# A change to a kernel

A Trainium2 kernel in raw Bass. Each change is traced through the code before it is run; then its result is given, and at the end why.

## The inputs

From the reference program:

~~~python
kernel_name = 'mk_hybrid_d1_jaxref_r8_1bf10c'
~~~

The reference program's inputs, by name, type and shape:

~~~text
L0_attn_a_x: float32 [4, 1024, 128]
L0_attn_a_W_kv: float32 [128, 32]
L0_attn_a_g_kv: float32 [32]
L0_attn_a_W_kdec: float32 [32, 128]
L0_attn_a_W_vdec: float32 [32, 128]
L0_attn_a_W_q: float32 [128, 64]
L0_attn_a_W_qdec: float32 [64, 128]
L0_attn_a_W_krope: float32 [128, 512]
L0_attn_a_W_qrope: float32 [64, 512]
L0_attn_a_W_o: float32 [128, 128]
L0_attn_b_time_decay: float32 [128]
L0_attn_b_time_first: float32 [128]
L0_attn_b_time_mix: float32 [128]
L0_attn_b_Wk: float32 [128, 128]
L0_attn_b_Wv: float32 [128, 128]
L0_attn_b_Wr: float32 [128, 128]
L0_attn_b_Wo: float32 [128, 128]
L0_ffn_W1: float32 [512, 128]
L0_ffn_b1: float32 [512]
L0_ffn_W2: float32 [128, 512]
L0_ffn_b2: float32 [128]
~~~

## The kernel

This version passes the check below. Parts that the changes do not touch are left out, as marked.

~~~python
import numpy as np
import concourse.bass as bass
from concourse import mybir
from contextlib import ExitStack
F32 = mybir.dt.float32
F32R = mybir.dt.float32r
BF16 = mybir.dt.bfloat16
ALU = mybir.AluOpType
ACT = mybir.ActivationFunctionType
AX = mybir.AxisListType
P = 128
B, T, C = 4, 1024, 128
NB = T // P
H = 512
NHEAD, HD, ROPE = 16, 8, 32
QR, KVR = 64, 32
G, HG = 4, 4
SCALE = float(1.0 / np.sqrt(np.float32(HD + ROPE)))
RMS_EPS, LN_EPS = 1e-6, 1e-5
NEVER = -3.0e38
NTERM = 3 * (HD + ROPE)
MROW = NTERM
VW = 32
ARING = 3
PRING = 8
STEPS = [(1, j) for j in range(NB)] + [(0, j) for j in range(NB // 2)]
NSTEP = len(STEPS)
PIECES = ([(h, i, 1) for h in range(HG) for i in range(NB // 2, NB)]
          + [(h, i, 0) for h in range(HG) for i in range(NB)])
NEED_FIRST_HALF = HG * NB // 2
NPIECE = len(PIECES)
SHARE = [8, 5, 5, 5, 5, 4, 3, 3, 4, 4, 2, 0]
LAST_SHARE = max(t for t in range(NSTEP) if SHARE[t])
assert sum(SHARE) == NPIECE and NPIECE % ARING == 0
UNITS = [("q", 1), ("k", 1), ("q", 0), ("k", 0)]
UNIT_STEP = {1: 0, 2: 1, 3: 2, 4: 3}
NDMA = 12
FF = 4 * C
NF = FF // P
NCH = 4
CHUNKS = B * T // H
PER_BATCH = T // H
NUNIT = 3 * CHUNKS
K_CLAMP, K_EPS = 60.0, 1e-16
BY_ACT = 1
NFIRST, NCONST, NLOAD = 6, 6, 10 + NF
SETUP = 4
TURN_AT = (6, 8)
def pieces_at(t):
    start = sum(SHARE[:t])
    return list(range(start, start + SHARE[t]))
def misc_uses(g, last):
    at = {t: [] for t in range(NSTEP)}
    rope_on = not (last and g >= 2)
    if rope_on:
        for t, u in UNIT_STEP.items():
            at[t].append(("rope", u))
    if g > 0:
        at[2].append(("turn", 0))
    at[10].append(("turn", 1))
    if g == 1 and not last:
        at[5].append(("xT", 0))
        at[6].append(("xT", 1))
        at[7].append(("kv", 0))
        at[8].append(("qT", 0))
        at[9].append(("qT", 1))
        at[10].append(("kvT", 0))
        at[11].append(("kvT", 1))
    if g == 2 and not last:
        at[5] += [("qc", 0), ("qc", 1)]
        at[6] += [("kc", 0), ("kc", 1)]
        at[7].append(("v", 0))
        at[8].append(("v", 1))
    if not (last and g == 3):
        at[11].append(("max", 0))
    return at
class Count:
    def __init__(self, keys, start, per, b):
        self.at = {}
        n = list(start)
        for use, key in enumerate(keys):
            bank = use % 2
            n[bank] += 1
            self.at[key] = (bank, b * per[bank] + n[bank])
        self.end = tuple(n)
    def __call__(self, *key):
        return self.at[key]
def build_program(nc, x, W_kv, g_kv, W_kdec, W_vdec, W_q, W_qdec, W_krope, W_qrope, W_o, time_decay, time_first, time_mix,
                  Wk, Wv, Wr, Wo, W1, b1, W2, b2, tables, out):
    with ExitStack() as ctx:
        def sb(name, shape, dt=F32):
            return ctx.enter_context(nc.sbuf_tensor(name, shape, dt))
        def sem(name):
            return ctx.enter_context(nc.semaphore(name))
        def view(base, at, *shape):
            size = int(np.prod(shape))
            flat = base[:] if len(base.shape) == 2 else base[:].rearrange("p a b -> p (a b)" if len(base.shape) == 3
                                                                          else "p a b c -> p (a b c)")
            part = flat[:, at:at + size]
            if len(shape) == 1:
                return part
            if len(shape) == 2:
                return part.rearrange("p (a b) -> p a b", a=shape[0])
            return part.rearrange("p (a b c) -> p a b c", a=shape[0], b=shape[1])
        table = sb("table", [P, 2 * T])
        ident = sb("ident", [P, P])
# ... lines 107 to 165 left out
        b1_col = sb("b1_col", [P, NF])
# ... lines 167 to 182 left out
        hid = view(probs, 0, NF, H)
        hid_hi = view(qs[0], 0, 2, NF, H)
        hid_lo = view(ks[0], 0, 2, NF, H)
        yT = view(oT, 0, H)
# ... lines 187 to 193 left out
        def bank(name):
            return ctx.enter_context(nc.psum_tensor(name, [P, H], F32))
# ... lines 196 to 199 left out
        t_ps = [a_ps[1], a_ps[2]]
        u_ps = [b_ps[0], b_ps[1], a_ps[0], acc]
        y_ps, z_ps = misc
        first_in = sem("first_in")
# ... lines 204 to 221 left out
        rope_split = sem("rope_split")
        half_in = [sem(f"half{i}_in") for i in range(2)]
        a_full = sem("a_full")
        max_done = sem("max_done")
# ... lines 226 to 229 left out
        probs_ready = sem("probs_ready")
        pv_done = sem("pv_done")
        acc_out = sem("acc_out")
        rsum_ready = sem("rsum_ready")
        loads = sem("loads")
        ones_ready = sem("ones_ready")
        edge_ready = sem("edge_ready")
        abs_sum = sem("abs_sum")
        abs_total = sem("abs_total")
        tern = sem("tern")
        turned = sem("turned")
        w_ready = sem("w_ready")
        col_step = sem("col_step")
        unmix_ready = sem("unmix_ready")
        stat_step = sem("stat_step")
        rs_ready = sem("rs_ready")
        shift_ready = sem("shift_ready")
        xh_ready = sem("xh_ready")
        t_full = sem("t_full")
        t_read = sem("t_read")
        lo_ready = sem("lo_ready")
        u_full = sem("u_full")
        gelu_done = sem("gelu_done")
        hi_ready = sem("hi_ready")
        act_hi = sem("act_hi")
        hid_split = sem("hid_split")
        last_split = sem("last_split")
        y_full = sem("y_full")
        y_read = sem("y_read")
        z_full = sem("z_full")
        added = sem("added")
        kmin_done = sem("kmin_done")
        exp_done = sem("exp_done")
        sig_done = sem("sig_done")
        wk_now = sem("wk_now")
        wkv_now = sem("wkv_now")
        edge_moved = sem("edge_moved")
        sums_moved = sem("sums_moved")
        kv_done = sem("kv_done")
        scanned = sem("scanned")
        pool_step = sem("pool_step")
        wk_ready = sem("wk_ready")
        rec_ready = sem("rec_ready")
        stored = sem("stored")
        x_rows = x.rearrange("b (i p) c -> p (b i) c", p=P)
        out_rows = out.rearrange("b (i p) c -> p (b i) c", p=P)
        def lin(b, per, c):
            return b * per + c
        def after(b, g, per, k):
            return b * (G * per) + (g * per + k + 1)
        def nxt(b, g, by):
            return (b + 1, g + by - G) if g + by >= G else (b, g + by)
        def first(b, g=0):
            return isinstance(b, int) and b == 0 and g == 0
        prep_keys = [("xT", 0), ("xT", 1), ("kv", 0), ("qT", 0), ("qT", 1), ("kvT", 0), ("kvT", 1),
                     ("qc", 0), ("qc", 1), ("kc", 0), ("kc", 1), ("v", 0), ("v", 1)]
        pro_work = (prep_keys[:5] + [("rope", 0), ("rope", 1)] + prep_keys[5:7] + [("rope", 2), ("rope", 3)] + prep_keys[7:])
        pro_keys = ([(*k, 0) for k in pro_work] + [("rope", u, 1) for u in range(4)] + [("max", 0, 0)])
        prologue = Count(pro_keys, (0, 0), (0, 0), 0)
        def body_keys(last):
            keys = [(*k, g) for g in range(G) for ks_ in misc_uses(g, last).values() for k in ks_]
            return keys + [("turn_end", 0, 0), ("hT", 0, 0), ("hT", 1, 0), ("wo", 0, 0), ("wo", 1, 0)]
        n_body = len(body_keys(False))
        def body_count(b, last):
            return Count(body_keys(last), prologue.end, ((n_body + 1) // 2, n_body // 2), b)
        def split(eng, b, g, u):
            n = after(b, g, 4, u)
            if isinstance(b, int) and n <= 4:
                eng.wait_ge(first_split, n)
            else:
                eng.wait_ge(rope_split, n - 4)
        def full(eng, use):
            eng.wait_ge(misc_full[use[0]], use[1])
            return misc[use[0]]
        def read(eng, use):
            eng.wait_ge(misc_read[use[0]], use[1])
        finals = body_count(B - 1, True)
        def high_ready(eng, n, f):
            if f < NF - BY_ACT:
                eng.wait_ge(hi_ready, (NF - BY_ACT) * n + f + 1)
            else:
                eng.wait_ge(act_hi, BY_ACT * n + f - (NF - BY_ACT) + 1)
        def split_done(eng, n, f):
            if f < NF - 1:
                eng.wait_ge(hid_split, (NF - 1) * n + f + 1)
            else:
                eng.wait_ge(last_split, n + 1)
        def phase(u):
            return u // CHUNKS
        def is_ff(u):
            return 0 <= u < NUNIT and phase(u) != 1
        def is_rwkv(u):
            return 0 <= u < NUNIT and phase(u) == 1
        def ff_before(u):
            return min(u, CHUNKS) + max(u - 2 * CHUNKS, 0)
        def rw_before(u):
            return min(max(u - CHUNKS, 0), CHUNKS)
        def banks_before(u):
            return NF * ff_before(u) + 3 * rw_before(u)
        block = ctx.enter_context(nc.Block())
        @block.tensor
        def _(pe):
            def take(use):
                bank, n = use
                if not (isinstance(n, int) and n == 1):
                    pe.wait_ge(misc_read[bank], n - 1)
                return misc[bank]
            def give(ins, use):
                ins.then_inc(misc_full[use[0]], 1)
            def prep(bn, name, k, use, count, g):
                ps = take(use)
                cols = slice(k * H, (k + 1) * H)
                if name == "xT":
                    pe.wait_ge(ln_step, lin(bn, 4, 4))
                    for i in range(4):
                        ins = nc.tensor.transpose(ps[:, i * P:(i + 1) * P], xn[:, 4 * k + i, :], ident[:])
                elif name == "kv":
                    read(pe, count("xT", 0, g))
                    read(pe, count("xT", 1, g))
                    for i in range(NB):
                        ins = nc.tensor.matmul(ps[:, i * KVR:(i + 1) * KVR], xT[:, i * P:(i + 1) * P], w_kv[:],
                                               start=True, stop=True)
                elif name == "qT":
                    ins = nc.tensor.matmul(ps[0:QR, :], w_q[:], xT[:, cols], start=True, stop=True)
                elif name == "kvT":
                    pe.wait_ge(kv_step, lin(bn, 4, 4))
                    for i in range(4):
                        ins = nc.tensor.transpose(ps[0:KVR, i * P:(i + 1) * P], kvn[:, 4 * k + i, :], ident[:])
                elif name == "qc":
                    ins = nc.tensor.matmul(ps[:, :], w_qdec[:], qT[:, cols], start=True, stop=True)
                elif name == "kc":
                    ins = nc.tensor.matmul(ps[:, :], w_kdec[:], kvT[:, cols], start=True, stop=True)
                elif name == "v":
                    for i in range(4):
                        at = (4 * k + i) * P
                        ins = nc.tensor.matmul(ps[:, i * P:(i + 1) * P], kvT[:, at:at + P], w_vdec[:],
                                               start=True, stop=True)
                give(ins, use)
            def rope_unit(gg, u, use):
                name, k = UNITS[u]
                ps = take(use)
                w, src = (w_qrope, qT) if name == "q" else (w_krope, xT)
                give(nc.tensor.matmul(ps[:, :], w[:, gg, :], src[:, k * H:(k + 1) * H], start=True, stop=True), use)
            def piece(b, g, n):
                h, i, kh = PIECES[n]
                q, k = qs[g % 2], ks[g % 2]
                if n == 0:
                    pe.wait_ge(half_in[1], after(b, g, 16 * NDMA, 16 * NDMA - 1))
                if n == NEED_FIRST_HALF:
                    pe.wait_ge(half_in[0], after(b, g, 16 * NDMA, 16 * NDMA - 1))
                if not (first(b, g) and n < ARING):
                    pe.wait_ge(max_done, after(b, g, NPIECE, n - ARING))
                end = min(P * (i + 1), H * (kh + 1))
                width = end - kh * H
                wide = max(width, 2 * P)
                ps = a_ps[n % ARING]
                nc.tensor.matmul(ps[:, 0:wide], q[0:NTERM, h, i * P:(i + 1) * P], k[0:NTERM, h, kh * H:kh * H + wide],
                                 start=True, stop=True).then_inc(a_full, 1)
            def turn_max(b, g, use):
                ps = take(use)
                pe.wait_ge(max_joined, after(b, g, 1, 0))
                give(nc.tensor.transpose(ps[0:HG * NB, 0:P], mx[:, 0, :, :].rearrange("p h i -> p (h i)"), ident[:]), use)
            def scores(b, g, t, h):
# ... lines 393 to 395 left out
                if n == 0:
                    pe.wait_ge(m_in, after(b, g, 32, 31))
                if not (g == 0 and n < 2):
                    pe.wait_ge(probs_ready, after(b, g, 4 * NSTEP, n - 2))
                q0 = max(c * H, j * P)
                wide0 = min(q0, (c + 1) * H - 2 * P)
                diagonal = j * P >= c * H
                ps = b_ps[n % 2]
                ins = nc.tensor.matmul(ps[:, wide0 - c * H:H], k[0:MROW + 2, h, j * P:(j + 1) * P],
                                       q[0:MROW + 2, h, wide0:(c + 1) * H], start=True, stop=not diagonal)
                if diagonal:
                    d0 = q0 - c * H
                    ins = nc.tensor.matmul(ps[:, d0:d0 + P], ident_b[:], future_rows[:], start=False, stop=True)
                ins.then_inc(b_full, 1)
            def values(b, g, t):
# ... lines 411 to 414 left out
                if t == 0:
                    pe.wait_ge(v_set, lin(b, 1, 1))
                pe.wait_ge(probs_ready, after(b, g, 4 * NSTEP, 4 * t + 3))
                last_j = NB - 1 if c == 1 else NB // 2 - 1
                for h in range(HG):
                    ins = nc.tensor.matmul(acc[32 * h:32 * h + VW, lo:H], v_now[:, j, HG * g + h, :],
                                           probs[:, (4 * t + h) % PRING, lo:H], start=(j == 0), stop=(j == last_j))
                ins.then_inc(pv_done, 1)
            def turn_half(b, g, c, use):
                ps = take(use)
                pe.wait_ge(acc_out, lin(b, 2 * G, 2 * g + 2 - c))
                for i in range(4):
                    ins = nc.tensor.transpose(ps[:, i * P:(i + 1) * P], oT[:, c, i * P:(i + 1) * P], ident[:])
                give(ins, use)
# ... lines 429 to 500 left out
            def turn_rows(u):
                pe.wait_ge(xh_ready, u + 1)
                if u >= 2:
                    pe.wait_ge(t_read, u - 1)
                    if is_ff(u - 2):
                        pe.wait_ge(lo_ready, ff_before(u - 2) + 1)
                for i in range(NCH):
                    ins = nc.tensor.transpose(t_ps[u % 2][:, i * P:(i + 1) * P], xh[:, u % 2, i, :], ident[:])
                ins.then_inc(t_full, 1)
            def free_bank(u, f):
                if u > 0 and is_ff(u - 1):
                    pe.wait_ge(gelu_done, NF * ff_before(u - 1) + f + 1)
                elif is_rwkv(u - 1) and f < 3:
                    if f == 0:
                        pe.wait_ge(kmin_done, rw_before(u - 1) + 1)
                    elif f == 1:
                        pe.wait_ge(kv_done, rw_before(u - 1) + 1)
                    else:
                        pe.wait_ge(sig_done, rw_before(u - 1) + 1)
            def hidden(u):
                pe.wait_ge(lo_ready, ff_before(u) + 1)
                for f in range(NF):
                    free_bank(u, f)
                    nc.tensor.matmul(u_ps[f][:, :], w1T[:, f, :], xT_hi[:, u % 2, :], start=True, stop=False)
                    nc.tensor.matmul(u_ps[f][:, :], w1T[:, f, :], xT_lo[:, u % 2, :], start=False, stop=True).then_inc(u_full, 1)
            def outputs(u):
                n = ff_before(u)
                split_done(pe, n, NF - 2)
                split_done(pe, n, NF - 1)
                if n > 0:
                    pe.wait_ge(y_read, n)
                for f in range(NF):
                    nc.tensor.matmul(y_ps[:, :], w2T[:, f, :], hid_hi[:, u % 2, f, :], start=(f == 0), stop=False)
                    ins = nc.tensor.matmul(y_ps[:, :], w2T[:, f, :], hid_lo[:, u % 2, f, :], start=False, stop=(f == NF - 1))
                ins.then_inc(y_full, 1)
            def turn_outputs(u):
                pe.wait_ge(y_read, ff_before(u) + 1)
                if u > 0:
                    pe.wait_ge(added, u)
                for i in range(NCH):
                    ins = nc.tensor.transpose(z_ps[:, i * P:(i + 1) * P], yT[:, i * P:(i + 1) * P], ident[:])
                ins.then_inc(z_full, 1)
            def kvr(u):
                n = rw_before(u)
                pe.wait_ge(t_read, u + 1)
                if n % PER_BATCH:
                    pe.wait_ge(edge_moved, n // PER_BATCH + 1)
                for f in range(3):
                    free_bank(u, f)
                    nc.tensor.matmul(u_ps[f][:, :], w_own[:, f, :], xw[:, u % 2, 1:1 + H], start=True, stop=False)
                    nc.tensor.matmul(u_ps[f][:, :], w_former[:, f, :], xw[:, u % 2, 0:H], start=False, stop=True).then_inc(u_full, 1)
            def project(u):
                pe.wait_ge(pool_step, 3 * (rw_before(u) + 1))
                pe.wait_ge(added, u)
                for i in range(NCH):
                    ins = nc.tensor.matmul(z_ps[:, i * P:(i + 1) * P], mixed[:, i * P:(i + 1) * P], wrT[:, 3, :],
                                           start=True, stop=True)
                ins.then_inc(z_full, 1)
            def setup(t):
                if t == 1:
                    pe.wait_ge(ones_ready, 2)
                    for m in range(2):
                        pe.wait_ge(abs_sum, m + 1)
                        nc.tensor.matmul(a_ps[0][:, m:m + 1], ones[:], wsum[:, m:m + 1], start=True, stop=True).then_inc(abs_total, 1)
                if t == 3:
                    pe.wait_ge(loads, 16 * NLOAD)
# ... lines 567 to 618 left out
        def _(act):
            def prep(bn, name, k, use):
# ... lines 621 to 625 left out
                if name == "qc" and k == 0 and not first(bn):
                    for i in range(2):
                        act.wait_ge(half_in[i], lin(bn, 16 * NDMA * G, 0))
                ps = full(act, use)
                free = misc_read[use[0]]
# ... lines 631 to 636 left out
                elif name == "v":
                    nc.scalar.activation(v_next[:, 4 * k:4 * k + 4, :].rearrange("p i c -> p (i c)"), ps[:, :],
                                         ACT.Copy).then_inc(free, 1)
                else:
                    x_ = 0 if name == "qc" else 1
                    nc.scalar.activation(cont_hi[:, x_, cols], ps[:, :], ACT.Copy).then_inc(cont_rounded, 1)
            def rope_rows(b, g, u, use):
                name, k = UNITS[u]
                x_ = 0 if name == "q" else 1
                cols = slice(k * H, (k + 1) * H)
                ps = full(act, use)
                if not first(b, g):
                    split(act, b, g, u - 4)
                nc.scalar.activation(raw[:, x_, cols], ps[:, :], ACT.Copy).then_inc(misc_read[use[0]], 1)
            def exponential(b, g, t, h):
                c, j = STEPS[t]
                n = 4 * t + h
                lo = max(c * H, j * P) - c * H
                act.wait_ge(b_full, after(b, g, 4 * NSTEP, n))
                if h == 0 and not (g == 0 and t < 2):
                    act.wait_ge(pv_done, after(b, g, NSTEP, t - 2))
                nc.scalar.activation(probs[:, n % PRING, lo:H], b_ps[n % 2][:, lo:H], ACT.Exp,
                                     scale=SCALE).then_inc(probs_ready, 1)
            def copies(b, g, t, last, count):
                br, gr = nxt(b, g, 2)
                for name, k in misc_uses(g, last)[t]:
                    if name == "rope":
                        rope_rows(br, gr, k, count(name, k, g))
                    else:
                        prep(b + 1, name, k, count(name, k, g))
            def body(b, last):
# ... lines 668 to 682 left out
                if last:
                    for k in range(2):
                        act.wait_ge(half_in[k], 16 * NDMA * G * B)
                    take_rows(0)
                for k in range(2):
# ... lines 688 to 690 left out
            def apply(u):
                n = u % CHUNKS
                act.wait_ge(shift_ready, u + 1)
                if u >= 2:
                    act.wait_ge(t_full, u - 1)
                for i in range(NCH):
                    ins = nc.scalar.activation(xh[:, u % 2, i, :], xs[:, n * NCH + i, :], ACT.Identity,
                                               bias=shift[:, u % 2, i:i + 1], scale=rs[:, u % 2, i:i + 1])
                ins.then_inc(xh_ready, 1)
            def take_rows(u):
                act.wait_ge(t_full, u + 1)
                if is_ff(u):
                    if u >= 2 and is_ff(u - 2):
                        act.wait_ge(u_full, banks_before(u - 1))
                    nc.scalar.activation(xT_hi[:, u % 2, :], t_ps[u % 2][:, :], ACT.Copy).then_inc(t_read, 1)
                else:
                    n = rw_before(u)
                    if n >= 2:
                        act.wait_ge(u_full, banks_before(u - 1))
                        if n % PER_BATCH == 0:
                            act.wait_ge(edge_moved, n // PER_BATCH)
                    nc.scalar.activation(xw[:, u % 2, 1:1 + H], t_ps[u % 2][:, :], ACT.Copy).then_inc(t_read, 1)
                    if n % PER_BATCH:
                        act.wait_ge(t_read, u)
                        nc.scalar.activation(xw[:, u % 2, 0:1], xw[:, 1 - u % 2, H:1 + H], ACT.Copy).then_inc(edge_moved, 1)
            def gelus(u):
                n = ff_before(u)
                for f in range(NF):
                    act.wait_ge(u_full, banks_before(u) + f + 1)
                    if n > 0:
                        split_done(act, n - 1, f)
                    if f >= NF - BY_ACT:
                        if n >= 2:
                            act.wait_ge(y_full, n - 1)
                        nc.scalar.activation(hid_hi[:, u % 2, f, :], u_ps[f][:, :], ACT.Gelu, bias=b1_col[:, f:f + 1]).then_inc(act_hi, 1)
                    nc.scalar.activation(hid[:, f, :], u_ps[f][:, :], ACT.Gelu, bias=b1_col[:, f:f + 1]).then_inc(gelu_done, 1)
            def out_rows_(u):
                n = ff_before(u)
                act.wait_ge(y_full, n + 1)
                if n > 0:
                    act.wait_ge(z_full, u)
                nc.scalar.activation(yT[:, :], y_ps[:, :], ACT.Identity, bias=b2_col[:, 0:1]).then_inc(y_read, 1)
            def rwkv_maps(u):
                n = rw_before(u)
                act.wait_ge(kmin_done, n + 1)
                if n > 0:
                    act.wait_ge(kv_done, n)
                    act.wait_ge(scanned, 2 * n)
                    act.wait_ge(wk_now, n)
                nc.scalar.activation(ek[:, :], kmin[:, :], ACT.Exp).then_inc(exp_done, 1)
                act.wait_ge(exp_done, n + 1)
                if n > 0:
                    act.wait_ge(wk_ready, n)
                nc.scalar.activation(wk0[:, :], ek[:, :], ACT.Identity, bias=eps_col[:, 0:1], scale=first_w[:, 0:1]).then_inc(wk_now, 1)
                act.wait_ge(kv_done, n + 1)
                if n > 0:
                    act.wait_ge(pool_step, 3 * n - 2)
                nc.scalar.activation(wkv0[:, :], kv[:, :], ACT.Copy, scale=first_w[:, 0:1]).then_inc(wkv_now, 1)
                act.wait_ge(u_full, banks_before(u) + 3)
                if n > 0:
                    act.wait_ge(pool_step, 3 * n)
                nc.scalar.activation(sig[:, :], u_ps[2][:, :], ACT.Sigmoid).then_inc(sig_done, 1)
            act.wait_ge(first_in, 16 * NFIRST)
            for name, k in pro_work:
# ... lines 755 to 767 left out
                if name == "rope":
                    rope_rows(0, 0, k, prologue(name, k, 0))
                else:
                    prep(0, name, k, prologue(name, k, 0))
            for u in range(4):
# ... lines 773 to 775 left out
            for b in range(B - 1):
                body(b, False)
            body(B - 1, True)
            act.wait_ge(col_step, 3)
            act.wait_ge(ones_ready, 2)
            act.wait_ge(pv_done, NSTEP * G * B)
            for u in range(NUNIT + 1):
# ... lines 783 to 786 left out
                if u + 2 < NUNIT:
                    apply(u + 2)
                if is_ff(u):
                    gelus(u)
                elif is_rwkv(u):
                    rwkv_maps(u)
                if is_ff(u - 1):
                    out_rows_(u - 1)
        @block.vector
        def _(dve):
            def ln_stats(bn):
                dve.wait_ge(x_in[bn], 16)
                for i in range(NB):
                    ins = nc.vector.bn_stats(stats[:, i, :], xs[:, bn * NB + i, :])
                ins.then_inc(ln_step, 1)
                dve.wait_ge(ln_step, lin(bn, 4, 1))
                for i in range(NB):
                    ins = nc.vector.bn_aggr(mv[:, i, :], stats[:, i, :])
                ins.then_inc(ln_step, 1)
                dve.wait_ge(ln_step, lin(bn, 4, 2))
                nc.vector.tensor_scalar(var_eps[:], mv[:, :, 1], LN_EPS, None, ALU.add).then_inc(ln_step, 1)
            def ln_apply(bn):
                dve.wait_ge(rstd_ready, lin(bn, 2, 1))
                for i in range(NB):
                    ins = nc.vector.tensor_scalar(xn[:, i, :], xs[:, bn * NB + i, :], mv[:, i, 0:1], rstd[:, i:i + 1],
                                                  ALU.subtract, ALU.mult)
                ins.then_inc(ln_step, 1)
            def kv_squares(bn, use):
                ps = full(dve, use)
                nc.vector.tensor_copy(kvn[:].rearrange("p i r -> p (i r)"), ps[:, 0:NB * KVR]).then_inc(misc_read[use[0]], 1)
                read(dve, use)
                nc.vector.tensor_tensor(kvsq[:], kvn[:], kvn[:], ALU.mult).then_inc(kv_step, 1)
                dve.wait_ge(kv_step, lin(bn, 4, 1))
                nc.vector.tensor_reduce(kvss[:], kvsq[:], AX.X, ALU.add).then_inc(kv_step, 1)
                dve.wait_ge(kv_step, lin(bn, 4, 2))
                nc.vector.tensor_scalar(kvms[:], kvss[:], 1.0 / KVR, RMS_EPS, ALU.mult, ALU.add).then_inc(kv_step, 1)
            def kv_apply(bn):
                dve.wait_ge(rstd_ready, lin(bn, 2, 2))
                for i in range(NB):
                    ins = nc.vector.tensor_scalar(kvn[:, i, :], kvn[:, i, :], kvr[:, i:i + 1], None, ALU.mult)
                ins.then_inc(kv_step, 1)
            def content_low(bn, name, k, use):
                x_ = 0 if name == "qc" else 1
                cols = slice(k * H, (k + 1) * H)
                dve.wait_ge(cont_rounded, lin(bn, 4, 2 * x_ + k + 1))
                ps = misc[use[0]]
                nc.vector.tensor_tensor(cont_lo[:, x_, cols], ps[:, :], cont_hi[:, x_, cols].bitcast(F32),
                                        ALU.subtract).then_inc(misc_read[use[0]], 1)
            def set_v(bn, use):
                read(dve, use)
                nc.vector.tensor_copy(v_now[:, :, :, 0:HD], v_next[:].rearrange("p i (h d) -> p i h d", d=HD)).then_inc(v_set, 1)
            def maximum(b, g, n):
                h, i, kh = PIECES[n]
                width = min(P * (i + 1), H * (kh + 1)) - kh * H
                diagonal = kh == i // (NB // 2)
                dve.wait_ge(a_full, after(b, g, NPIECE, n))
                if n == 0 and not first(b, g):
                    dve.wait_ge(max_joined, after(b, g, 1, -1))
                ps, dst = a_ps[n % ARING][:, 0:width], mx[:, kh, h, i:i + 1]
                if diagonal:
                    ins = nc.vector.tensor_tensor_reduce(ps, ps, future_strip[:, H - width:H], 1.0, NEVER, ALU.add,
                                                         ALU.max, accum_out=dst)
                else:
                    ins = nc.vector.tensor_reduce(dst, ps, AX.X, ALU.max)
                ins.then_inc(max_done, 1)
            def join_max(b, g):
                dve.wait_ge(max_done, after(b, g, NPIECE, NPIECE - 1))
                half = NB // 2
                nc.vector.tensor_tensor(mx[:, 0, :, half:NB], mx[:, 0, :, half:NB], mx[:, 1, :, half:NB],
                                        ALU.max).then_inc(max_joined, 1)
            def split_max(b, g, use):
                ps = full(dve, use)
                if not first(b, g):
                    dve.wait_ge(m_in, after(b, g, 32, -1))
                nc.vector.tensor_copy(m_hi, ps[0:HG * NB, 0:P]).then_inc(max_rounded, 1)
                dve.wait_ge(max_rounded, after(b, g, 1, 0))
                nc.vector.tensor_tensor(m_lo, ps[0:HG * NB, 0:P], m_hi.bitcast(F32),
                                        ALU.subtract).then_inc(misc_read[use[0]], 1)
            def copy_acc(b, g, c):
                dve.wait_ge(pv_done, after(b, g, NSTEP, NB - 1 if c == 1 else NSTEP - 1))
                nc.vector.tensor_copy(oT[:, c, :], acc[:, :]).then_inc(acc_out, 1)
            def normalise(b, g, c, use):
                ps = full(dve, use)[:, :].rearrange("p (i h v) -> p i h v", i=4, v=VW)
                nc.vector.reciprocal(rsum[:, c, :, :], ps[:, :, :, HD]).then_inc(rsum_ready, 1)
                dve.wait_ge(rsum_ready, lin(b, 2 * G, 2 * g + 2 - c))
                w = HG * HD
                dst = heads[:, 4 * c:4 * c + 4, g * w:(g + 1) * w].rearrange("p i (h d) -> p i h d", d=HD)
                nc.vector.tensor_tensor(dst, ps[:, :, :, 0:HD],
                                        rsum[:, c, :, :].unsqueeze(3).broadcast_to([P, 4, HG, HD]),
                                        ALU.mult).then_inc(misc_read[use[0]], 1)
            def stats_of(u):
                n = u % CHUNKS
                if phase(u) == 0:
                    read(dve, body_count(n // PER_BATCH, n // PER_BATCH == B - 1)("wo", n % PER_BATCH, 0))
                else:
                    dve.wait_ge(added, u - CHUNKS + 1)
                for i in range(NCH):
                    ins = nc.vector.bn_stats(st[:, u % 2, i, :], xs[:, n * NCH + i, :])
                ins.then_inc(stat_step, 1)
                dve.wait_ge(stat_step, 3 * u + 1)
                for i in range(NCH):
                    ins = nc.vector.bn_aggr(mv2[:, u % 2, i, :], st[:, u % 2, i, :])
                ins.then_inc(stat_step, 1)
                dve.wait_ge(stat_step, 3 * u + 2)
                if u >= 2:
                    dve.wait_ge(shift_ready, u - 1)
                nc.vector.tensor_scalar(minus_mean[:, u % 2, :], mv2[:, u % 2, :, 0], -1.0, None, ALU.mult)
                nc.vector.tensor_scalar(ve[:, u % 2, :], mv2[:, u % 2, :, 1], LN_EPS, None, ALU.add).then_inc(stat_step, 1)
            def low_rows(u):
                dve.wait_ge(t_read, u + 1)
                if u >= 2 and is_ff(u - 2):
                    dve.wait_ge(u_full, banks_before(u - 1))
                nc.vector.tensor_tensor(xT_lo[:, u % 2, :], t_ps[u % 2][:, :], xT_hi[:, u % 2, :].bitcast(F32),
                                        ALU.subtract).then_inc(lo_ready, 1)
            def hidden_high(u):
                n = ff_before(u)
                for f in range(NF - BY_ACT):
                    dve.wait_ge(gelu_done, NF * n + f + 1)
                    if n >= 2:
                        dve.wait_ge(y_full, n - 1)
                    nc.vector.tensor_copy(hid_hi[:, u % 2, f, :], hid[:, f, :]).then_inc(hi_ready, 1)
            def hidden_last_low(u):
                n = ff_before(u)
                f = NF - 1
                dve.wait_ge(gelu_done, NF * n + f + 1)
                if n >= 2:
                    dve.wait_ge(y_full, n - 1)
                nc.vector.tensor_tensor(hid_lo[:, u % 2, f, :], hid[:, f, :], hid_hi[:, u % 2, f, :].bitcast(F32),
                                        ALU.subtract).then_inc(last_split, 1)
            def add(u):
                n = u % CHUNKS
                dve.wait_ge(z_full, u + 1)
                rows = xs[:, n * NCH:(n + 1) * NCH, :].rearrange("p i c -> p (i c)")
                nc.vector.tensor_tensor(rows, z_ps[:, :], rows, ALU.add).then_inc(added, 1)
            def clamp(u):
                n = rw_before(u)
                dve.wait_ge(u_full, banks_before(u) + 1)
                if n > 0:
                    dve.wait_ge(exp_done, n)
                nc.vector.tensor_scalar(kmin[:, :], u_ps[0][:, :], K_CLAMP, None, ALU.min).then_inc(kmin_done, 1)
            def rwkv_sums(u):
                n = rw_before(u)
                p_ = u % 2
                start = [0.0, 0.0]
                if n % PER_BATCH:
                    start = [sk[:, 1 - p_, H:1 + H], skv[:, 1 - p_, H:1 + H]]
                    dve.wait_ge(scanned, 2 * n)
                    nc.vector.tensor_copy(sk[:, p_, 0:1], start[0]).then_inc(sums_moved, 1)
                    nc.vector.tensor_copy(skv[:, p_, 0:1], start[1]).then_inc(sums_moved, 1)
                    dve.wait_ge(sums_moved, 2 * (n // PER_BATCH + 1))
                dve.wait_ge(u_full, banks_before(u) + 2)
                dve.wait_ge(exp_done, n + 1)
                if n > 0:
                    dve.wait_ge(wkv_now, n)
                    dve.wait_ge(scanned, 2 * n)
                nc.vector.tensor_tensor(kv[:, :], u_ps[1][:, :], ek[:, :], ALU.mult).then_inc(kv_done, 1)
                rate_ = decay[:, 0:1].broadcast_to([P, H])
                if n >= 2:
                    dve.wait_ge(wk_ready, n - 1)
                    dve.wait_ge(pool_step, 3 * n - 5)
                nc.vector.tensor_tensor_scan(sk[:, p_, 1:1 + H], rate_, ek[:, :], start[0], ALU.mult, ALU.add).then_inc(scanned, 1)
                dve.wait_ge(kv_done, n + 1)
                nc.vector.tensor_tensor_scan(skv[:, p_, 1:1 + H], rate_, kv[:, :], start[1], ALU.mult, ALU.add).then_inc(scanned, 1)
            def rwkv_ratio(u):
                n = rw_before(u)
                dve.wait_ge(wk_ready, n + 1)
                if n > 0:
                    dve.wait_ge(pool_step, 3 * n - 1)
                nc.vector.reciprocal(rec[:, :], wk[:, :]).then_inc(rec_ready, 1)
# ... lines 956 to 958 left out
                def step(k, ins):
                    ins.then_inc(tern, 1)
                    dve.wait_ge(tern, 8 * m + k)
# ... lines 962 to 969 left out
            def setup(t):
                if t == 0:
                    dve.wait_ge(loads, 16 * NLOAD)
                    for m, w in enumerate((w1, w2)):
                        nc.vector.tensor_reduce(wsum[:, m:m + 1], w[:], AX.XY, ALU.add, apply_absolute_value=True).then_inc(abs_sum, 1)
                    nc.vector.tensor_scalar(unmix[:], cols_in[:, 2:3], -1.0, 1.0, ALU.mult, ALU.add).then_inc(unmix_ready, 1)
                if t == 2:
                    ternary(0, w1)
                if t == 4:
# ... lines 979 to 985 left out
                    for k in range(2):
                        dve.wait_ge(half_in[k], 16 * NDMA * G * B)
                for m, w, bank_ in ((0, w1T, a_ps[2]), (1, w2T, a_ps[0])):
                    if t == TURN_AT[m]:
# ... lines 990 to 995 left out
            def body(b, last):
                count = body_count(b, last)
                for g in range(G):
# ... lines 999 to 1001 left out
                    for t in range(NSTEP):
# ... lines 1003 to 1018 left out
                        if not last and (g, t) == (1, 9):
                            kv_apply(b + 1)
                        if not last and g == 2 and t in (6, 7):
                            for k in range(2):
                                name = "qc" if t == 6 else "kc"
                                content_low(b + 1, name, k, count(name, k, 2))
                        if more:
# ... lines 1026 to 1034 left out
                normalise(b, G - 1, 0, count("turn_end", 0, 0))
                if not last:
                    set_v(b + 1, count("v", 1, 2))
                for k in range(2):
# ... lines 1039 to 1043 left out
            def rope_first(u, use):
                name, k = UNITS[u]
                x_ = 0 if name == "q" else 1
                cols = slice(k * H, (k + 1) * H)
                r, s = raw[:, x_, cols], swp[:, x_, cols]
# ... lines 1049 to 1082 left out
            for n in range(NPIECE):
                maximum(0, 0, n)
            join_max(0, 0)
            split_max(0, 0, prologue("max", 0, 0))
            dve.wait_ge(minus_rows_in, 16 * 2 * HG)
            for b in range(B - 1):
                body(b, False)
            body(B - 1, True)
            dve.wait_ge(pv_done, NSTEP * G * B)
            for t_ in (xw, sk, skv):
                nc.vector.memset(t_[:, 0, 0:1], 0.0).then_inc(edge_ready, 1)
            dve.wait_ge(col_step, 3)
            stats_of(2)
            for u in range(NUNIT + 2):
                if is_ff(u + 1):
                    low_rows(u + 1)
                if is_rwkv(u):
                    clamp(u)
                if u + 3 < NUNIT:
                    stats_of(u + 3)
                if is_ff(u):
                    hidden_high(u)
                elif is_rwkv(u):
                    rwkv_sums(u)
                if u > 1:
                    add(u - 2)
                if is_ff(u):
                    hidden_last_low(u)
                elif is_rwkv(u):
                    rwkv_ratio(u)
        @block.gpsimd
        def _(pool):
            def power(bn, which):
                if which == 0:
                    pool.wait_ge(ln_step, lin(bn, 4, 3))
                    nc.gpsimd.tensor_tensor(rstd[:], var_eps[:], half_neg[:], ALU.pow).then_inc(rstd_ready, 1)
                else:
                    pool.wait_ge(kv_step, lin(bn, 4, 3))
                    nc.gpsimd.tensor_tensor(kvr[:], kvms[:], half_neg[:], ALU.pow).then_inc(rstd_ready, 1)
                pool.wait_ge(rstd_ready, lin(bn, 2, which + 1))
            def rope(b, g, u, use):
                name, k = UNITS[u]
                x_ = 0 if name == "q" else 1
                cols = slice(k * H, (k + 1) * H)
                r, s = raw[:, x_, cols], swp[:, x_, cols]
                read(pool, use)
                if not ((b, g) == (0, 1) and u == 0):
                    split(pool, b, g, u - 1)
                for n, (to, at) in enumerate(((0, P // 2), (P // 2, 0))):
                    if n == 1:
                        pool.wait_ge(rope_mul, after(b, g, 16, 4 * u - 16))
                    nc.gpsimd.tensor_tensor(swp[to:to + P // 2, x_, cols], raw[at:at + P // 2, x_, cols],
                                            sin[at:at + P // 2, cols], ALU.mult).then_inc(rope_mul, 1)
                pool.wait_ge(rope_mul, after(b, g, 16, 4 * u - 15))
                nc.gpsimd.tensor_tensor(r, r, cos[:, cols], ALU.mult).then_inc(rope_mul, 1)
                pool.wait_ge(rope_mul, after(b, g, 16, 4 * u - 14))
                nc.gpsimd.tensor_tensor(r, r, s, ALU.add).then_inc(rope_mul, 1)
                if True:
                    pool.wait_ge(half_in[k], after(b, g, 16 * NDMA, -1))
                pool.wait_ge(rope_mul, after(b, g, 16, 4 * u - 13))
                nc.gpsimd.tensor_scalar(rope_hi[:, x_, cols], r, 1.0, 0.0, ALU.mult, ALU.add).then_inc(rope_rounded, 1)
                pool.wait_ge(rope_rounded, after(b, g, 4, u - 4))
                nc.gpsimd.tensor_tensor(rope_lo[:, x_, cols], r, rope_hi[:, x_, cols].bitcast(F32),
                                        ALU.subtract).then_inc(rope_split, 1)
            def body(b, last):
                count = body_count(b, last)
                for g in range(G):
                    br, gr = nxt(b, g, 2)
                    for u in range(4):
                        if not last and (g, u) == (0, 2):
                            power(b + 1, 0)
                        if not last and (g, u) == (1, 3):
                            power(b + 1, 1)
                        if not (last and g >= 2):
                            rope(br, gr, u, count("rope", u, g))
            def unit_power(u):
                pool.wait_ge(stat_step, 3 * u + 3)
                if u >= 2:
                    pool.wait_ge(xh_ready, u - 1)
                nc.gpsimd.tensor_tensor(rs[:, u % 2, :], ve[:, u % 2, :], half_neg[:, 0:NCH], ALU.pow).then_inc(rs_ready, 1)
                pool.wait_ge(rs_ready, u + 1)
                nc.gpsimd.tensor_tensor(shift[:, u % 2, :], minus_mean[:, u % 2, :], rs[:, u % 2, :], ALU.mult).then_inc(shift_ready, 1)
            def hidden_low(u):
                n = ff_before(u)
                for f in range(NF - 1):
                    pool.wait_ge(gelu_done, NF * n + f + 1)
                    high_ready(pool, n, f)
                    if n >= 2:
                        pool.wait_ge(y_full, n - 1)
                    nc.gpsimd.tensor_tensor(hid_lo[:, u % 2, f, :], hid[:, f, :], hid_hi[:, u % 2, f, :].bitcast(F32),
                                            ALU.subtract).then_inc(hid_split, 1)
            def rwkv_adds(u):
# ... lines 1175 to 1186 left out
            def rwkv_products(u):
                n = rw_before(u)
                pool.wait_ge(rec_ready, n + 1)
                pool.wait_ge(pool_step, 3 * n + 1)
                nc.gpsimd.tensor_tensor(wkv[:, :], wkv[:, :], rec[:, :], ALU.mult).then_inc(pool_step, 1)
                pool.wait_ge(sig_done, n + 1)
                pool.wait_ge(pool_step, 3 * n + 2)
                if n > 0:
                    pool.wait_ge(z_full, u)
                nc.gpsimd.tensor_tensor(mixed[:, :], wkv[:, :], sig[:, :], ALU.mult).then_inc(pool_step, 1)
# ... lines 1197 to 1204 left out
            for b in range(B - 1):
                body(b, False)
            body(B - 1, True)
            nc.gpsimd.memset(ones[:], 1.0).then_inc(ones_ready, 1)
            nc.gpsimd.memset(eps_col[:], K_EPS).then_inc(ones_ready, 1)
# ... lines 1210 to 1213 left out
            for u in range(NUNIT + 1):
                if is_rwkv(u):
                    rwkv_adds(u)
                if u + 3 < NUNIT:
                    unit_power(u + 3)
                if is_ff(u):
                    hidden_low(u)
                elif is_rwkv(u):
                    rwkv_products(u)
        @block.sync
        def _(sp):
            def load_x(bn):
                rows = slice(bn * NB, (bn + 1) * NB)
                sp.dma_start(xs[:, rows, :], x_rows[:, rows, :]).then_inc(x_in[bn], 16)
            def load_weights():
                for dst, src in ((w1[:], W1.rearrange("(c p) d -> p c d", p=P)),
                                 (w2[:], W2.rearrange("d (c f) -> d c f", f=P)),
                                 *[(b1_col[:, f:f + 1], b1[f * P:(f + 1) * P].rearrange("(p o) -> p o", o=1)) for f in range(NF)], (b2_col[:], b2.rearrange("(p o) -> p o", o=1)),
                                 (wr_raw[:, 0, :], Wk), (wr_raw[:, 1, :], Wv), (wr_raw[:, 2, :], Wr), (wr_raw[:, 3, :], Wo),
                                 (cols_in[:, 0:1], time_decay.rearrange("(p o) -> p o", o=1)),
                                 (cols_in[:, 1:2], time_first.rearrange("(p o) -> p o", o=1)),
                                 (cols_in[:, 2:3], time_mix.rearrange("(p o) -> p o", o=1))):
                    sp.dma_start(dst, src).then_inc(loads, 16)
            def fill(b, g, k):
                split(sp, b, g, 1 if k == 1 else 3)
                q, kk = qs[g % 2], ks[g % 2]
                cols = slice(k * H, (k + 1) * H)
                w = HG * HD
                for x_, dst, order in ((0, q, (0, 0, 1)), (1, kk, (0, 1, 0))):
                    for n, low in enumerate(order):
                        r = (rope_lo if low else rope_hi)[:, x_, cols]
                        c = (cont_lo if low else cont_hi)[g * w:(g + 1) * w, x_, cols]
                        sp.dma_start(dst[ROPE * n:ROPE * (n + 1), :, cols].bitcast(F32), r.bitcast(F32)).then_inc(half_in[k], 16)
                        r0 = 3 * ROPE + HD * n
                        sp.dma_start(dst[r0:r0 + HD, :, cols].bitcast(F32), c.bitcast(F32)).then_inc(half_in[k], 16)
            def fill_max(b, g, use):
                read(sp, use)
                q = qs[g % 2]
                sp.dma_start(q[MROW:MROW + 1, :, :].bitcast(F32), m_hi.bitcast(F32)).then_inc(m_in, 16)
                sp.dma_start(q[MROW + 1:MROW + 2, :, :].bitcast(F32), m_lo.bitcast(F32)).then_inc(m_in, 16)
            def body(b, last):
                count = body_count(b, last)
                for g in range(G):
# ... lines 1257 to 1261 left out
                    if not (last and g >= 2):
                        if g == 2:
                            read(sp, count("kc", 1, 2))
                        sp.wait_ge(b_full, after(b, g, 4 * NSTEP, 4 * NB - 1))
                        fill(br, gr, 1)
                    if not (last and g == G - 1):
                        fill_max(ba, ga, count("max", 0, g))
                    if not (last and g >= 2):
                        sp.wait_ge(b_full, after(b, g, 4 * NSTEP, 4 * NSTEP - 1))
                        fill(br, gr, 0)
            first_sources = [(ident[:], tables[:, 2 * T:2 * T + P]), (future_strip[:, H - P:H], tables[:, 2 * T + P:2 * T + 2 * P]),
# ... lines 1273 to 1303 left out
def shape_tables():
    inv_freq = 1.0 / 10000.0 ** (np.arange(0, ROPE, 2, dtype=np.float32) / ROPE)
    freqs = np.outer(np.arange(T, dtype=np.float32), inv_freq)
    emb = np.concatenate([freqs, freqs], -1).astype(np.float32)
    sign = np.where(np.arange(ROPE) < ROPE // 2, 1.0, -1.0).astype(np.float32)[:, None]
    cos = np.repeat(np.cos(emb).T, HG, 0)
    sin = np.repeat(np.sin(emb).T * sign, HG, 0)
    future = np.where(np.arange(P)[None, :] > np.arange(P)[:, None], -3.0e38, 0.0)
    return np.concatenate([cos, sin, np.eye(P), future, future.T], 1).astype(np.float32)
_INS = ["L0_attn_a_x", "L0_attn_a_W_kv", "L0_attn_a_g_kv", "L0_attn_a_W_kdec", "L0_attn_a_W_vdec", "L0_attn_a_W_q",
# ... lines 1314 to 1316 left out
def kernel(**inputs):
# ... lines 1318 to 1321 left out
    for name in _INS + _INS2:
        a = np.ascontiguousarray(inputs[name])
        arrays[name] = a
        aps[name] = nc.dram_tensor(name, a.shape, mybir.dt.from_np(a.dtype), kind="ExternalInput").ap()
    arrays["tables"] = shape_tables()
    tables = nc.dram_tensor("tables", arrays["tables"].shape, F32, kind="ExternalInput").ap()
    out = nc.dram_tensor("out", (B, T, C), F32, kind="ExternalOutput").ap()
# ... lines 1329 to 1332 left out
~~~

## The check

Each version is built for the chip and then run in the instruction-level simulator with its race detector on. The run must end, and the outputs must be finite and agree with the reference within bounds. A version can fail by a data race, a semaphore race, a deadlock, NaN or inf, wrong values, a read of memory that it has not written, or a refusal by the build. The simulator fills memory that was never written with NaN and refuses most reads of bytes that still belong to an earlier tile.

## Change 1, to the kernel above

~~~diff
--- before.py
+++ after.py
@@ -42,7 +42,7 @@
 PER_BATCH = T // H
 NUNIT = 3 * CHUNKS
 K_CLAMP, K_EPS = 60.0, 1e-16
-BY_ACT = 1
+BY_ACT = 0
 NFIRST, NCONST, NLOAD = 6, 6, 10 + NF
 SETUP = 4
 TURN_AT = (6, 8)
@@ -909,6 +909,7 @@
                 n = ff_before(u)
                 f = NF - 1
                 dve.wait_ge(gelu_done, NF * n + f + 1)
+                high_ready(dve, n, f)
                 if n >= 2:
                     dve.wait_ge(y_full, n - 1)
                 nc.vector.tensor_tensor(hid_lo[:, u % 2, f, :], hid[:, f, :], hid_hi[:, u % 2, f, :].bitcast(F32),
@@ -1104,10 +1105,10 @@
                     hidden_high(u)
                 elif is_rwkv(u):
                     rwkv_sums(u)
+                if is_ff(u):
+                    hidden_last_low(u)
                 if u > 1:
                     add(u - 2)
-                if is_ff(u):
-                    hidden_last_low(u)
                 elif is_rwkv(u):
                     rwkv_ratio(u)
         @block.gpsimd
~~~

### Trace

1. The hunks in order.
 - `BY_ACT = 1` becomes 0. This touches `hid_hi[:, :, 3, :]`, `hi_ready` and `act_hi`, through `high_ready`, `gelus` and `hidden_high`.
 - `hidden_last_low` gains `high_ready(dve, n, f)` with f = 3.
 - In the vector loop, `hidden_last_low(u)` moves ahead of `add(u - 2)`. The line `elif is_rwkv(u): rwkv_ratio(u)` now follows `if u > 1:`.

2. Constants: H = 512 and B·T = 4096, so `CHUNKS` = 8 and `NUNIT` = 24. FF = 512 gives `NF` = 4. Units 0–7 and 16–23 are feed-forward, and units 8–15 are rwkv.

3. Who writes `hid_hi` at f = 3 now? In `gelus`, `if f >= NF - BY_ACT` reads f >= 4 and is never true, so `act_hi` never rises. `hidden_high` runs `for f in range(4)`, and its `tensor_copy(hid_hi[:, u % 2, f, :], hid[:, f, :])` covers f = 3 after `gelu_done` ≥ 4n+4. Every f therefore has a writer. The operands are SBUF tensors on VectorE, which is the form f = 0..2 already used.

4. Does any wait still use `act_hi`? `high_ready` tests `f < NF - BY_ACT`, i.e. f < 4. All its calls have f ≤ 3, so they wait on `hi_ready`. The counts for unit 0 are 1, 2, 3, 4; for n = 1 they are 5..8; for n = 15 they are 61..64. `hidden_high` makes four increments per unit, which matches.

5. Is the same-engine read of `hid_hi[..3..]` ordered? The Trainium skill says that VectorE's pipeline flush does not make a same-engine read-after-write safe without a semaphore. The added line waits for `hi_ready` ≥ 4n+4 between the copy and the subtraction, so this pair is ordered.

6. Reuse of the halves: for n >= 2, `hidden_high` waits for `y_full` ≥ n-1, so the matmuls of unit n-2 have read that half. `outputs` waits for `split_done` at f = 2 and f = 3. `last_split` follows the subtraction, which itself followed the copy, so TensorE sees both parts. The ScalarE rewrite of `hid[:, 3, :]` waits for `last_split` ≥ n through `split_done(act, n - 1, f)`. That covers both VectorE readers.

7. Can `hidden_last_low(u)` ahead of `add(u - 2)` close a cycle in units 0–7? It needs gelu 3 of unit u, whose bank needs only the gelus of u-1. `turn_outputs(u - 2)` waits for `added` ≥ u-2, supplied by `add(u - 3)` one vector trip earlier. `hidden_high(u)` now also needs gelu 3 before the add. TensorE's outer loop is left out, so its exact interleaving cannot be read, but no printed wait makes gelu 3 of u need `add(u - 2)`.

8. Which `if` owns the `elif` now? The text after the change is: `if is_ff(u): hidden_last_low(u)`, then `if u > 1: add(u - 2)` with `elif is_rwkv(u): rwkv_ratio(u)`. The syntax is legal, and the branch is taken only when u ≤ 1 and u is rwkv. By hand: u = 0 and u = 1 are feed-forward, so there is no ratio. u = 8 runs `add(6)` and skips the ratio. u = 15 runs `add(13)` and skips it. u = 25 runs `add(23)`. `rwkv_ratio` is never issued.

9. What depended on it? Its last line, `nc.vector.reciprocal(rec[:, :], wk[:, :]).then_inc(rec_ready, 1)`, is the printed producer of `rec_ready`. In `rwkv_products(8)`, n = 0 and Pool executes `pool.wait_ge(rec_ready, 1)`. The count stays 0. Pool stops there, so `pool_step` cannot reach 3.

10. Following the stop outward: `project(8)` waits for `pool_step` ≥ 3, so TensorE never gives `z_full` = 9. VectorE's `add(8)` at u = 10 waits for `z_full` ≥ 9. ScalarE's `rwkv_maps(9)` waits for `wk_ready` or `pool_step` values from later Pool trips. The body of `rwkv_adds` is partly left out, but Pool's stop is in printed lines after it. No alternate producer of `rec_ready` is visible, and nothing can release the chain.

11. Does something fail earlier? The units before 8 have ordered accesses by steps 3–7, and the skipped call removes instructions without adding a read of unwritten `rec`, since the multiply sits behind the wait. The build sees valid instructions.

12. Weighing: the `BY_ACT` move and its added wait hold together. The re-attached `elif` drops all eight reciprocals on every schedule, and Pool waits for ever at the first rwkv unit. The forecast is a deadlock.

Verdict before the run: it deadlocks (chance of passing: 2 in 100).

### Result

The version deadlocked.

~~~text
DeadlockException: Deadlock detected!
simulate(): machine quiescent with 14 timeline(s) still parked — deadlock:
  Core 0: PL is stuck at I-12813 (EventSemaphore, just before kernel.py:1192): rec_ready (Sem175) is 0 and must be >= 1. Nothing found on this core adds to it.
  Core 0: PE is stuck at I-5753 (Matmult, kernel.py:550): sig_done (Sem166) is 1 and must be >= 2. ACT I-8475 (Activation, kernel.py:752) would add 1, but ACT is stuck at it; 6 more instructions would add to it.
  Core 0: SP is stuck at I-13619 (DMACopy, kernel.py:1303): added (Sem163) is 8 and must be >= 17. DVE I-11388 (TensorTensor, kernel.py:921) would add 1, but comes 5 instructions after I-11380, where DVE is stuck; 15 more instructions would add to it.
  Core 0: DVE is stuck at I-11380 (EventSemaphore, just before kernel.py:943): exp_done (Sem165) is 2 and must be >= 3. ACT I-8491 (Activation, kernel.py:740) would add 1, but comes 12 instructions after I-8475, where ACT is stuck; 5 more instructions would add to it.
  Core 0: ACT is stuck at I-8475 (Activation, kernel.py:752): pool_step (Sem173) is 1 and must be >= 3. PL I-12814 (TensorTensor, kernel.py:1192) would add 1, but comes 1 instruction after I-12813, where PL is stuck; 22 more instructions would add to it.
~~~

## Trying a fix

Steps 8 and 9 found this fault: PL is stuck with `rec_ready` (Sem175) at 0, needing 1, and "Nothing found on this core adds to it". The repair must issue `rwkv_ratio(u)` for units 8 to 15, after `add(u - 2)`, under an `if` of its own.

~~~diff
--- before.py
+++ after.py
@@ -1110,5 +1110,5 @@
                 if u > 1:
                     add(u - 2)
-                elif is_rwkv(u):
+                if is_rwkv(u):
                     rwkv_ratio(u)
         @block.gpsimd
~~~

All eight reciprocals return, so `rec_ready` rises once per rwkv unit, in the order the passing kernel had. The new risk is units 16 to 23, which the deadlock hid: `hidden_last_low(u)` now precedes `add(u - 2)`. It needs gelu 3, but `hidden_high(u)` already needed gelus 0 to 2 before that add, and bank 3 comes from the same `hidden(u)` loop. The left-out TensorE loop leaves a small doubt; a pass is expected. Chance of passing: 95 in 100.

The patched version passed the check.

The pass confirms that the separate `if is_rwkv(u):` cures the fault, with `hidden_last_low(u)` still ahead of `add(u - 2)` through units 16 to 23; the patched version was not run on a chip. It adds no wait and gives up no part of the change. `BY_ACT = 0`, the added `high_ready` and the move passed together, so none is proven alone. The try's "must" is stricter than the fault requires: placing `elif is_rwkv(u): rwkv_ratio(u)` directly under `if is_ff(u): hidden_last_low(u)`, before the add, would also issue all eight reciprocals. That order was not run.

## Why change 1 failed

The deciding rule is plain Python: an `elif` belongs to the `if` directly before it in the same chain. Before the change that was `if is_ff(u):`, so every rwkv unit reached `rwkv_ratio`. The rest is a wait that nothing can meet. A chip would hang too (not run): the Trainium skill, in "Debugging Trainium Hangs", lists unsatisfiable semaphore waits as a cause of hangs.

The trace in hindsight. The forecast was right; steps 8 and 9 decided it. Step 10 is false in two phrases. The body of `rwkv_adds` is left out whole, not "partly". The other is that `rwkv_maps(9)` waits for values "from later Pool trips". With n = 1 it asks `wk_ready` ≥ 1 and `pool_step` ≥ 1 and ≥ 3; the 3 comes from the stopped trip 8 itself. Step 10's `project(8)` and `add(8)` waits are real, but the engines park elsewhere: TensorE in `kvr(10)`, VectorE in `rwkv_sums(10)`, before `add(8)`. Step 7 left the TensorE loop unread. The first run got through units 0 to 7 in the new order, and the patched version kept that order and passed, units 16 to 23 included. The message settles that the unseen lines hold no other producer of `rec_ready`.

To carry over. When a hunk moves an `if` block inside an if/elif chain, check which `if` each `elif` now follows, and run the branch for the units it serves to see that every semaphore increment in it is still issued.
